# A change to a kernel

A Trainium2 kernel in raw Bass. Each change is traced through the code before it is run; then its result is given, and at the end why.

## The inputs

From the reference program:

~~~python
kernel_name = 'mk_cond_seq_d2_seqx_r8_9f6b7b'
~~~

The reference program's inputs, by name, type and shape:

~~~text
x: float32 [128, 32, 128]
cond_1024: float32 [128, 128]
L0_cond_Wqkv: float32 [128, 384]
L0_cond_bqkv: float32 [384]
L0_cond_Wproj: float32 [128, 128]
L0_cond_bproj: float32 [128]
L0_cond_W1: float32 [128, 512]
L0_cond_b1: float32 [512]
L0_cond_W2: float32 [512, 128]
L0_cond_b2: float32 [128]
L0_cond_Wt: float32 [128, 768]
L0_cond_bt: float32 [768]
L0_cond_g1: float32 [128]
L0_cond_be1: float32 [128]
L0_cond_g2: float32 [128]
L0_cond_be2: float32 [128]
L1_cond_norm1_w: float32 [128]
L1_cond_film1_w: float32 [128, 256]
L1_cond_film1_b: float32 [256]
L1_cond_q_w: float32 [128, 128]
L1_cond_q_b: float32 [128]
L1_cond_k_w: float32 [128, 128]
L1_cond_k_b: float32 [128]
L1_cond_v_w: float32 [128, 128]
L1_cond_v_b: float32 [128]
L1_cond_proj_w: float32 [128, 128]
L1_cond_proj_b: float32 [128]
L1_cond_norm2_w: float32 [128]
L1_cond_film2_w: float32 [128, 256]
L1_cond_film2_b: float32 [256]
L1_cond_mlp_w1: float32 [128, 512]
L1_cond_mlp_b1: float32 [512]
L1_cond_mlp_w2: float32 [512, 128]
L1_cond_mlp_b2: float32 [128]
~~~

## The kernel

This version passes the check below. Parts that the changes do not touch are left out, as marked.

~~~python
from contextlib import ExitStack
import concourse.bass as bass
from concourse import mybir
F32 = mybir.dt.float32
ALU = mybir.AluOpType
ACT = mybir.ActivationFunctionType
AX_X = mybir.AxisListType.X
P = 128
D = 128
NB = 128
L = 32
H, HD = 16, 8
FF = 512
NC = FF // P
TB = P // L
NT = NB * L // P
TG = 4
NG = NT // TG
GB = TG * TB
GN = TG * P
HQ = 4
VW = HD + 1
OW = H * VW
SCALE0 = HD ** -0.5
SCALE1 = D ** -0.5
W_NAMES = [("Wt", 6 * D), ("film1", 2 * D), ("film2", 2 * D), ("Wproj", D), ("v1", D), ("proj1", D),
           ("Wqkv", 3 * D), ("W1_0", FF), ("W2_0", FF), ("q1", D), ("k1", D), ("W1_1", FF), ("W2_1", FF)]
W_AT, W_ALL = {}, 0
# ... lines 29 to 31 left out
C_NAMES = [("bt", 6), ("g1", 1), ("be1", 1), ("g2", 1), ("be2", 1), ("bq", 1), ("bk", 1), ("bv", 1), ("b1_0", NC),
           ("n1", 1), ("n2", 1), ("f1b", 2), ("f2b", 2), ("q1b", 1), ("k1b", 1), ("v1b", 1), ("b1_1", NC)]
C_AT, C_ALL = {}, 0
# ... lines 35 to 37 left out
R_NAMES = ["gate0", "gate1", "bproj0", "b2_0", "bproj1", "b2_1"]
def build(nc, x, cond, weights, columns, rows, out):
    with ExitStack() as ctx:
        def sb(name, shape):
            return ctx.enter_context(nc.sbuf_tensor(name, shape, F32))
        def sem(name):
            return ctx.enter_context(nc.semaphore(name))
        gates_d = nc.dram_tensor("gates_scratch", [TB, 2, NT, D], F32, kind="Internal").ap()
        values_d = nc.dram_tensor("values_scratch", [2, P, TG * OW], F32, kind="Internal").ap()
        X = sb("X", [P, NT, D])
        gate = sb("gate", [P, 2, NT, D])
        W = sb("W", [P, W_ALL])
# ... lines 50 to 53 left out
        A, B = sb("A", [D, 4 * NB]), sb("B", [D, 4 * NB])
# ... lines 55 to 63 left out
        xhat = sb("xhat", [P, 2, GN])
        hA, h = sb("hA", [P, 2, GN]), sb("h", [P, 2, GN])
        Qs, Ks = sb("Qs", [P, 2, GN]), sb("Ks", [P, 2, GN])
        Vs = sb("Vs", [P, 2, TG * OW])
        Kx = sb("Kx", [P, 2, HQ, GN])
        Vx = sb("Vx", [P, 2, HQ, GB * HQ * VW])
        smax = sb("smax", [P, 2, TB * HQ])
        Sc = sb("Sc", [P, GN])
        Ss = sb("Ss", [P, 2, 2, GN])
        PT = sb("PT", [P, 2, GN])
        Ss1, St1 = sb("Ss1", [P, 2, P]), sb("St1", [P, 2, 2 * P])
        rden, On, OTs = sb("rden", [P, 2, 2 * H]), sb("On", [P, 2, GN]), sb("OTs", [P, 2, GN])
        xg, yG, gb = sb("xg", [P, 2, GN]), sb("yG", [P, GN]), sb("gb", [P, GN])
        max1, den1, rden1 = sb("max1", [P, TG]), sb("den1", [P, TG]), sb("rden1", [P, TG])
        ssq, squares = sb("ssq", [P, 2, TG]), sb("squares", [P, TG, D])
        gT = Kx
        bank = [ctx.enter_context(nc.psum_tensor(f"bank{i}", [P, 512], F32)) for i in range(8)]
        hT_ps, y_ps = bank[0], bank[1]
        x_in = [sem(f"x_in{i}") for i in range(5)]
        cond_in, col_in, row_in, wt_in, wrest_in, wmlp_in = (sem(n) for n in ("cond_in", "col_in", "row_in", "wt_in", "wrest_in", "wmlp_in"))
        consts_ready, zeros_ready = sem("consts_ready"), sem("zeros_ready")
        exp_c, dve_pre = sem("exp_c"), sem("dve_pre")
        condT_ready, ct_ready = sem("condT_ready"), sem("ct_ready")
        film_ready, gate_ready, ab_ready = sem("film_ready"), sem("gate_ready"), sem("ab_ready")
        gates_stored = sem("gates_stored")
        gates_in = [sem(f"gates_in{i}") for i in range(2)]
        fold_ready, fold_copied, rows_ready = sem("fold_ready"), sem("fold_copied"), sem("rows_ready")
        stats_done, mv_done, v_ready, rstd_ready = sem("stats_done"), sem("mv_done"), sem("v_ready"), sem("rstd_ready")
        pool_chain, dve_chain = sem("pool_chain"), sem("dve_chain")
        xhat_ready, hT_ready, hA_ready, h_ready = (
            sem(n) for n in ("xhat_ready", "hT_ready", "hA_ready", "h_ready"))
        gb_ready, xg_ready, y_ready, y_used, x_updated = (
            sem(n) for n in ("gb_ready", "xg_ready", "y_ready", "y_used", "x_updated"))
        q_ready, k_ready, v0_ready = sem("q_ready"), sem("k_ready"), sem("v0_ready")
        q_moved, k_moved, v_moved, k_placed = (sem(n) for n in ("q_moved", "k_moved", "v_moved", "k_placed"))
        k_spread = [sem(f"k_spread{i}") for i in range(2)]
        v_stored = [sem(f"v_stored{i}") for i in range(2)]
        v_spread = [sem(f"v_spread{i}") for i in range(2)]
        s_ready, s_copied, pv_done = sem("s_ready"), sem("s_copied"), sem("pv_done")
        smax_ready = [sem(f"smax_ready{i}") for i in range(2)]
        s_shifted = [sem(f"s_shifted{i}") for i in range(2)]
        st_ready = [sem(f"st_ready{i}") for i in range(2)]
        pt_ready = [sem(f"pt_ready{i}") for i in range(2)]
        rden_ready, o_used, ot_ready, ot_moved = (sem(n) for n in ("rden_ready", "o_used", "ot_ready", "ot_moved"))
        qkv1_ready, qk1_moved, v1_moved, s1_ready, max1_ready, s1_used, p1_ready, den1_ready, rden1_ready, p1_scaled, pt1_ready, ssq_ready = (
            sem(n) for n in ("qkv1_ready", "qk1_moved", "v1_moved", "s1_ready", "max1_ready", "s1_used", "p1_ready", "den1_ready",
                             "rden1_ready", "p1_scaled", "pt1_ready", "ssq_ready"))
        u_ready, g_ready = sem("u_ready"), sem("g_ready")
        out_done = sem("out_done")
        def w(name, i=0, n=D):
            at = W_AT[name][0] + i * n
            return W[:, at:at + n]
        def c(name, i=0):
            at = C_AT[name][0] + i
            return col[:, at:at + 1]
        def r(name):
            return row[:, R_NAMES.index(name), :]
        def by_tile(ap):
            return ap.rearrange("p (t d) -> p t d", t=TG)
        def by_seq(ap):
            return ap.rearrange("p (b t) -> p b t", t=L)
        def over_keys(ap):
            return ap.unsqueeze(2).broadcast_to([P, TG, L])
        def wait(eng, s, n):
            if not isinstance(n, int) or n > 0:
                eng.wait_ge(s, n)
        def group_steps(eng, step, first=1, turns=3):
            for g in range(first):
                step(g, g % 2)
            with eng.Fori(0, turns) as i:
                step(i * 2 + first, first % 2)
                step(i * 2 + first + 1, (first + 1) % 2)
            for g in range(first + 2 * turns, NG):
                step(g, g % 2)
        def known(g, low, high):
            return not isinstance(g, int) or low <= g < high
        def x_group(gg):
            if isinstance(gg, int):
                g = gg % NG
                return slice(g * TG, (g + 1) * TG)
            return bass.ds(((gg) % NG) * TG, TG)
        def x_tile(gg, t):
            if isinstance(gg, int):
                return slice((gg % NG) * TG + t, (gg % NG) * TG + t + 1)
            return bass.ds((gg % NG) * TG + t, 1)
        def seqs(gg):
            if isinstance(gg, int):
                return slice(gg * GB, (gg + 1) * GB)
            return bass.ds(gg * GB, GB)
        def of_half(half):
            return range(half * GB // 2, (half + 1) * GB // 2)
        def slot(b):
            return b % (GB // 2) // 2
        def rows_at(b, a):
            return L * ((a + b % 2 * 2) % HQ)
        def at_v(b, a):
            return (b % TB * TG + b // TB) * HQ * VW + a * VW
        def ot_bank(g):
            return bank[1] if isinstance(g, int) and g == NG - 1 else bank[3]
        def y0_bank(g):
            return y_ps if isinstance(g, int) and g == NG - 1 else hT_ps
        def one(gg):
            return slice(gg, gg + 1) if isinstance(gg, int) else bass.ds(gg, 1)
        block = ctx.enter_context(nc.Block())
        @block.sync
        def _(sp):
            xv = x.rearrange("(i p) d -> p i d", p=P)
            ov = out.rearrange("(i p) d -> p i d", p=P)
            sp.dma_start(c_tok[:, :], cond).then_inc(cond_in, 16)
            sp.dma_start(X[:, 0:TG, :], xv[:, 0:TG, :]).then_inc(x_in[0], 16)
            lo, hi = W_AT["Wt"][0], W_AT["Wproj"][0]
            sp.dma_start(W[:, lo:hi], weights[:, lo:hi]).then_inc(wt_in, 16)
            for g in range(1, 4):
                sp.dma_start(X[:, TG * g:TG * (g + 1), :], xv[:, TG * g:TG * (g + 1), :]).then_inc(x_in[g], 16)
            sp.dma_start(X[:, 4 * TG:, :], xv[:, 4 * TG:, :]).then_inc(x_in[4], 16)
            def spread_k(g, p):
                sp.wait_ge(k_moved, g + 1)
                sp.wait_ge(s_ready, 2 * g - 2)
                for r in range(HQ):
                    sp.dma_start(Kx[r:P:HQ, p, r, :], Ks[r:P:HQ, p, :]).then_inc(k_spread[p], 16)
            def spread_v(g, p):
                sp.wait_ge(v_moved, g + 1)
                wait(sp, v_spread[p], 16 * HQ * (g // 2))
                sp.dma_start(values_d[p], Vs[:, p, :]).then_inc(v_stored[p], 16)
                sp.wait_ge(v_stored[p], 16 * (g // 2 + 1))
                wait(sp, pv_done, 2 * g - 2)
                src = values_d[p].rearrange("(q m) (r f) -> r m q f", q=TB, r=HQ)
                for r in range(HQ):
                    sp.dma_start(Vx[L * r:L * (r + 1), p, r, :].rearrange("m (q f) -> m q f", q=TB),
                                 src[r]).then_inc(v_spread[p], 16)
            def spread_gates(i, n, pieces):
                size = NT // pieces
                tiles = slice(n * size, (n + 1) * size)
                wait(sp, gates_in[i], 16 * TB * n)
                for b in range(TB):
                    sp.dma_start(gate[L * b:L * (b + 1), i, tiles, :].rearrange("p t d -> p (t d)"),
                                 gates_d[b:b + 1, i, tiles, :].rearrange("o t d -> o (t d)")
                                 .broadcast_to([L, size * D])).then_inc(gates_in[i], 16)
            sp.wait_ge(gate_ready, 1)
            for b in range(TB):
                sp.dma_start(gates_d[b].rearrange("i t d -> t i d"),
                             gate_b[b:NB:TB, :].rearrange("t (i d) -> t i d", i=2)).then_inc(gates_stored, 16)
            sp.wait_ge(zeros_ready, 1)
            spread_v(0, 0)
            sp.wait_ge(gates_stored, 16 * TB)
            spread_gates(0, 0, NG)
            for g in range(1, NG):
# ... lines 211 to 217 left out
            for g in range(NG - 1):
                sp.wait_ge(x_updated, 3 * NG + 2 + g)
                sp.dma_start(ov[:, x_group(g), :], X[:, x_group(g), :]).then_inc(out_done, 16)
            for half in range(2):
                sp.wait_ge(x_updated, 4 * NG + 1 + half)
                tiles = slice(NT - TG + 2 * half, NT - TG + 2 * half + 2)
                sp.dma_start(ov[:, tiles, :], X[:, tiles, :]).then_inc(out_done, 16)
            sp.wait_ge(out_done, 16 * (NG + 1))
        @block.gpsimd
        def _(pool):
# ... lines 228 to 232 left out
            def power(gg, p, skipped=0):
                pool.wait_ge(v_ready, gg + 1)
                wait(pool, xhat_ready, gg - 1)
                pool.tensor_tensor(rstd[:, p, :], v_sb[:, p, :], minus_half[:, :], ALU.pow).then_inc(pool_chain, 1)
                pool.wait_ge(pool_chain, gg + 2 - skipped)
                pool.tensor_tensor(shift[:, p, :], mk[:, p, :], rstd[:, p, :], ALU.mult).then_inc(rstd_ready, 1)
            def add_shift(gg, p, phase=0, g=-1):
                pool.wait_ge(hA_ready, gg + 1)
                if phase == 0:
                    wait(pool, v0_ready, g + 1)
                elif phase == 2:
                    pool.wait_ge(qkv1_ready, 3 * (g + 1))
                else:
                    pool.wait_ge(u_ready, NC * ((phase // 2) * NG + g + 1))
                pool.tensor_tensor(by_seq(h[:, p, :]), by_seq(hA[:, p, :]),
                                   B[:, seqs(gg)].unsqueeze(2).broadcast_to([P, GB, L]), ALU.add).then_inc(h_ready, 1)
            def subtract_max(g, half):
                hh = 2 * g + half
                pool.wait_ge(smax_ready[1], hh + 1)
                wait(pool, st_ready[1], hh - 1)
                pool.tensor_tensor(by_seq(Ss[:, half, 1, :]), by_seq(Sc[:, :]),
                                   smax[:, 1, :].unsqueeze(2).broadcast_to([P, TB * HQ, L]),
                                   ALU.subtract).then_inc(s_shifted[1], 1)
            def keep(phase, g, p):
                gg = phase * NG + g
                bias = r(["bproj0", "b2_0", "bproj1", "b2_1"][phase]).unsqueeze(1).broadcast_to([P, TG, D])
                wait(pool, x_updated, gg)
                if phase < 2:
                    wait(pool, xg_ready, gg)
                    pool.tensor_tensor(by_tile(gb[:, :]), gate[:, phase, x_group(g), :], bias,
                                       ALU.mult).then_inc(gb_ready, 1)
                    pool.wait_ge(gb_ready, gg + 1)
                    pool.tensor_tensor(by_tile(xg[:, p, :]), by_tile(gb[:, :]), X[:, x_group(g), :],
                                       ALU.add).then_inc(xg_ready, 1)
                else:
                    pool.tensor_tensor(by_tile(xg[:, p, :]), X[:, x_group(g), :], bias, ALU.add).then_inc(xg_ready, 1)
            def add_gated(phase, g, p):
                gg = phase * NG + g
                pool.wait_ge(y_used, gg + 2)
                at = x_group(g) if isinstance(g, int) else bass.ds((gg + NG) % NG * TG, TG)
                pool.tensor_tensor(X[:, at, :], by_tile(yG[:, :]), by_tile(xg[:, p, :]), ALU.add).then_inc(x_updated, 1)
            pool.memset(Vx[:, :, :, :], 0.0).then_inc(zeros_ready, 1)
            power(0, 0)
            power(1, 1)
            pool.wait_ge(ab_ready, 1)
            add_shift(0, 0)
            add_shift(1, 1)
            power(2, 0)
            pool.memset(yG[:, :], 0.0).then_inc(x_updated, 1)
            subtract_max(0, 0)
            def attention0(g, p):
                first = isinstance(g, int) and g == 0
                if not first:
                    power(g + 3, 1 - p)
                subtract_max(g, 1)
                add_shift(g + 2, p, 0, g)
                if first:
                    power(3, 1)
                else:
                    pool.wait_ge(gates_in[0], 16 * TB * (g + 1))
                    keep(0, g, p)
                if known(g, 0, NG - 1):
                    subtract_max(g + 1, 0)
                if not first:
                    add_gated(0, g - 1, 1 - p)
                else:
                    for i in range(5):
                        pool.wait_ge(x_in[i], 16)
                    pool.wait_ge(gates_in[0], 16 * TB)
                    pool.wait_ge(rows_ready, 1)
                    keep(0, g, p)
            def scale_rows(gg, p):
                pool.wait_ge(rstd_ready, gg + 1)
                if isinstance(gg, int) and gg == 2 * NG + 3:
                    pool.wait_ge(hT_ready, gg)
                else:
                    pool.wait_ge(hT_ready, gg - 1)
                at = x_group(gg % NG) if isinstance(gg, int) else bass.ds(gg % NG * TG, TG)
                pool.tensor_tensor(by_tile(xhat[:, p, :]), X[:, at, :],
                                   rstd[:, p, :].unsqueeze(2).broadcast_to([P, TG, D]), ALU.mult).then_inc(xhat_ready, 1)
            def power1(gg, p):
                pool.wait_ge(v_ready, gg + 1)
                wait(pool, xhat_ready, gg - 1)
                pool.tensor_tensor(rstd[:, p, :], v_sb[:, p, :], minus_half[:, :], ALU.pow).then_inc(rstd_ready, 1)
            def attention1(g, p):
                if isinstance(g, int) and g == 0:
                    pool.wait_ge(xg_ready, 2 * NG)
                    add_gated(1, 7, 1)
                power1(2 * NG + g + 3, 1 - p)
                scale_rows(2 * NG + g + 3, 1 - p)
                add_shift(2 * NG + g + 2, p, 2, g)
                keep(2, g, p)
            def mlp(phase):
                def step(g, p):
                    gg = phase * NG + g
                    first = isinstance(g, int) and g == 0
                    if phase == 1 and first:
                        power(gg + 3, 1 - p)
                        add_gated(0, 7, 1)
                        pool.wait_ge(gates_in[1], 16 * TB)
                        keep(1, 0, 0)
                        add_shift(gg + 2, p, phase, g)
                        return
                    if phase == 1 or known(g, 0, 6):
                        add_shift(gg + 2, p, phase, g)
                    if phase == 1:
                        power(gg + 3, 1 - p)
                    elif known(g, 0, 5):
                        power(gg + 3, 1 - p, NG)
                    if phase == 1:
                        add_gated(1, g - 1, 1 - p)
                        if p == 0:
                            pool.wait_ge(gates_in[1], 8 * TB * (g + 2))
                    keep(phase, g, p)
                return step
            group_steps(pool, attention0)
            group_steps(pool, mlp(1))
            group_steps(pool, attention1)
            group_steps(pool, mlp(3), turns=2)
        @block.vector
        def _(dve):
            links = [0]
            def link(ins):
                links[0] += 1
                ins.then_inc(dve_pre, 1)
                dve.wait_ge(dve_pre, links[0])
# ... lines 359 to 367 left out
            def row_stats(gg, tiles=range(TG)):
                for t in tiles:
                    last = dve.bn_stats(stats[:, t, :], X[:, x_tile(gg, t), :])
                if tiles[-1] == TG - 1:
                    last.then_inc(stats_done, 1)
            def aggregate(gg, p, layer0=False, skipped=0):
# ... lines 374 to 376 left out
                dve.wait_ge(mv_done, gg + 1 - skipped)
                wait(dve, rstd_ready, gg - 1)
                if layer0:
                    dve.tensor_scalar(mk[:, p, :], mv[:, :, 0], -1.0, None, ALU.mult).then_inc(dve_chain, 1)
                    dve.tensor_scalar(v_sb[:, p, :], mv[:, :, 1], 1e-5, None, ALU.add).then_inc(v_ready, 1)
                    return
                dve.scalar_tensor_tensor(out=sqm[:, :], in0=mv[:, :, 0], scalar=kind[:, 0, one(gg)], in1=mv[:, :, 0],
                                         op0=ALU.mult, op1=ALU.mult).then_inc(dve_chain, 1)
                dve.tensor_scalar(mk[:, p, :], mv[:, :, 0], kind[:, 1, one(gg)], None, ALU.mult)
                dve.wait_ge(dve_chain, gg + 1 - skipped)
                dve.scalar_tensor_tensor(out=v_sb[:, p, :], in0=sqm[:, :], scalar=kind[:, 2, one(gg)], in1=mv[:, :, 1],
                                         op0=ALU.add, op1=ALU.add).then_inc(v_ready, 1)
            def modulate(gg, p, stats_of=None):
                if stats_of is not None:
                    dve.wait_ge(stats_done, stats_of + 1)
                dve.wait_ge(hT_ready, gg + 1)
                wait(dve, h_ready, gg - 1)
                dve.tensor_tensor(by_seq(hA[:, p, :]), by_seq(hT_ps[:, :]),
                                  A[:, seqs(gg)].unsqueeze(2).broadcast_to([P, GB, L]), ALU.mult).then_inc(hA_ready, 1)
            def update(phase, g, p):
                gg = phase * NG + g
                dve.wait_ge(y_ready, gg + 1)
                if phase < 2:
                    dve.wait_ge(x_updated, gg + 1)
                    y = y_ps if phase == 1 else y0_bank(g)
                    dve.tensor_tensor(by_tile(yG[:, :]), by_tile(y[:, :]), gate[:, phase, x_group(g), :],
                                      ALU.mult).then_inc(y_used, 1)
                else:
                    dve.wait_ge(xg_ready, gg + 1)
                    dve.tensor_tensor(X[:, x_group(g), :], by_tile(y_ps[:, :]), by_tile(xg[:, p, :]),
                                      ALU.add).then_inc(x_updated, 1)
            def row_max(g, half, odd):
                hh = 2 * g + half
                if odd:
                    dve.wait_ge(s_copied, hh + 1)
                else:
                    dve.wait_ge(s_ready, hh + 1)
                dve.tensor_reduce(smax[:, odd, :], by_seq(Sc[:, :] if odd else bank[4][:, :]), AX_X,
                                  ALU.max).then_inc(smax_ready[odd], 1)
            def subtract_max(g, half):
                hh = 2 * g + half
                dve.wait_ge(smax_ready[0], hh + 1)
                wait(dve, st_ready[0], hh - 1)
                dve.tensor_tensor(by_seq(Ss[:, half, 0, :]), by_seq(bank[4][:, :]),
                                  smax[:, 0, :].unsqueeze(2).broadcast_to([P, TB * HQ, L]),
                                  ALU.subtract).then_inc(s_shifted[0], 1)
            def shift_scores(g, half):
                row_max(g, half, 0)
                subtract_max(g, half)
                row_max(g, half, 1)
            def place_k(g):
                dve.wait_ge(k_moved, g + 1)
                for r in (0, 1):
                    last = dve.tensor_scalar(Kx[:, g, r, :], Ks[:, g, :], r_mask[:, r:r + 1], None, ALU.mult)
                last.then_inc(k_placed, 1)
            o_bank = bank[6][:, 0:2 * OW].rearrange("p (n w) -> p n w", w=VW)
            def normalise(g, p, half):
                hh = 2 * g + half
                dve.wait_ge(pv_done, hh + 1)
                dve.reciprocal(rden[:, half, :].unsqueeze(2), o_bank[:, :, HD:VW]).then_inc(rden_ready, 1)
                dve.wait_ge(rden_ready, hh + 1)
                dve.tensor_tensor(On[:, p, 2 * P * half:2 * P * (half + 1)].rearrange("p (n d) -> p n d", d=HD),
                                  o_bank[:, :, 0:HD], rden[:, half, :].unsqueeze(2).broadcast_to([P, 2 * H, HD]),
                                  ALU.mult).then_inc(o_used, 1)
            def softmax1(g, p):
                dve.wait_ge(s1_ready, g + 1)
                dve.tensor_reduce(max1[:, :], by_seq(bank[7][:, 0:P]), AX_X, ALU.max).then_inc(max1_ready, 1)
                dve.wait_ge(max1_ready, g + 1)
                dve.tensor_tensor(by_seq(Ss1[:, p, :]), by_seq(bank[7][:, 0:P]), over_keys(max1[:, :]),
                                  ALU.subtract).then_inc(s1_used, 1)
            def normalise1(g, p):
                dve.wait_ge(p1_ready, g + 1)
                dve.tensor_reduce(den1[:, :], by_seq(St1[:, p, 0:P]), AX_X, ALU.add).then_inc(den1_ready, 1)
                dve.wait_ge(den1_ready, g + 1)
                dve.reciprocal(rden1[:, :], den1[:, :]).then_inc(rden1_ready, 1)
                dve.wait_ge(rden1_ready, g + 1)
                dve.tensor_tensor(by_seq(St1[:, p, P:2 * P]), by_seq(St1[:, p, 0:P]), over_keys(rden1[:, :]),
                                  ALU.mult).then_inc(p1_scaled, 1)
                dve.wait_ge(p1_scaled, g + 1)
                if known(g, 2, NG):
                    dve.wait_ge(y_ready, 2 * NG + g - 1)
                dve.transpose(PT[:, p, 0:P], St1[:, p, P:2 * P]).then_inc(pt1_ready, 1)
            def move_v1(g, p):
                dve.wait_ge(qkv1_ready, 3 * g + 3)
                if known(g, 2, NG):
                    dve.wait_ge(y_ready, 2 * NG + g - 1)
                dve.tensor_copy(Vs[:, p, 0:GN], bank[4][:, :]).then_inc(v1_moved, 1)
            def mean_square(gg, p):
                dve.wait_ge(ssq_ready, gg - 2 * NG - 2)
                wait(dve, rstd_ready, gg - 1)
                dve.tensor_scalar(v_sb[:, p, :], ssq[:, p, :], 1.0 / D, 1e-6, ALU.mult, ALU.add).then_inc(v_ready, 1)
            def first_stats(gg):
                dve.wait_ge(x_in[gg], 16)
                row_stats(gg)
                dve.wait_ge(stats_done, gg + 1)
                aggregate(gg, gg % 2, True)
# ... lines 473 to 477 left out
            link(dve.reciprocal(eT[:, :], sT[:, :]))
            dve.tensor_tensor(sT[:, :], cT[:, :], eT[:, :], ALU.mult).then_inc(y_used, 1)
            dve.wait_ge(col_in, 16)
            for n, (name, i) in enumerate((("bt", 1), ("bt", 4), ("f1b", 0), ("f2b", 0))):
                dve.tensor_scalar(one_plus[:, n:n + 1], c(name, i), 1.0, None, ALU.add)
            link(dve.tensor_scalar(q_bias[:, :], c("bq"), SCALE0, None, ALU.mult))
            dve.wait_ge(x_in[1], 16)
            row_stats(1)
            def film0(phase, g_, be, sh):
                dve.wait_ge(film_ready, phase + 1)
                at = slice(phase * NB, (phase + 1) * NB)
                scale_ps = bank[6 + phase][:, NB:2 * NB]
                shift_ps = bank[6 + phase][:, 0:NB]
                link(dve.tensor_scalar(t_mul[:, :], scale_ps, one_plus[:, phase:phase + 1], c(be), ALU.add, ALU.mult))
                dve.tensor_scalar(A[:, at], scale_ps, one_plus[:, phase:phase + 1], c(g_), ALU.add, ALU.mult)
                dve.scalar_tensor_tensor(out=B[:, at], in0=shift_ps, scalar=c("bt", sh), in1=t_mul[:, :],
                                         op0=ALU.add, op1=ALU.add).then_inc(ab_ready, 1)
            dve.wait_ge(stats_done, 2)
            aggregate(1, 1, True)
# ... lines 497 to 501 left out
            dve.tensor_tensor(gate_b[:, 0:D], bank[4][:, 0:D], r("gate0"), ALU.add)
            dve.tensor_tensor(gate_b[:, D:2 * D], bank[4][:, D:2 * D], r("gate1"), ALU.add).then_inc(gate_ready, 1)
            modulate(1, 1)
            film0(1, "g2", "be2", 3)
# ... lines 506 to 509 left out
            def film1():
                dve.wait_ge(film_ready, 3)
                for phase, (n_, f) in ((2, ("n1", "f1b")), (3, ("n2", "f2b"))):
                    at = slice(phase * NB, (phase + 1) * NB)
                    scale_ps = bank[3][:, (2 * phase - 4) * NB:(2 * phase - 3) * NB]
                    shift_ps = bank[3][:, (2 * phase - 3) * NB:(2 * phase - 2) * NB]
                    dve.tensor_scalar(A[:, at], scale_ps, one_plus[:, phase:phase + 1], c(n_), ALU.add, ALU.mult)
                    last = dve.tensor_scalar(B[:, at], shift_ps, c(f, 1), None, ALU.add)
                last.then_inc(ab_ready, 1)
            def attention0(g, p):
# ... lines 520 to 525 left out
                if first:
                    dve.wait_ge(x_in[4], 16)
                    first_stats(3)
                    film1()
                    dve.wait_ge(fold_ready, 1)
                    dve.tensor_copy(vT[:, :], hT_ps[:, 0:D]).then_inc(fold_copied, 1)
                if not last:
                    row_stats(g + 4)
                normalise(g, p, 0)
                if not last:
                    shift_scores(g + 1, 0)
                if not last:
                    dve.wait_ge(stats_done, g + 5)
                if not first:
                    dve.wait_ge(gates_in[0], 16 * TB * g)
                    update(0, g - 1, 1 - p)
                else:
                    dve.wait_ge(fold_ready, 2)
                    dve.tensor_copy(wvp[:, :], hT_ps[:, D:2 * D])
                    dve.tensor_tensor(r("bproj0"), hT_ps[:, 2 * D:3 * D], r("bproj0"), ALU.add)
                    dve.tensor_tensor(r("bproj1"), hT_ps[:, 3 * D:4 * D], r("bproj1"), ALU.add).then_inc(rows_ready, 1)
                if not last:
                    aggregate(g + 4, p, True)
            def mlp(phase):
                def step(g, p):
                    gg = phase * NG + g
                    skipped = 0 if phase == 1 else NG
                    if isinstance(g, int) and g == 0:
                        if phase == 1:
                            normalise(7, 1, 1)
                        else:
                            softmax1(7, 1)
                            update(2, 6, 0)
                            normalise1(7, 1)
                    first = isinstance(g, int) and g == 0
                    if phase < 3 or known(g, 0, 5):
                        row_stats(gg + 3)
                    if first and phase == 1:
                        dve.wait_ge(stats_done, gg + 4)
                        aggregate(gg + 3, 1)
                        update(0, 7, 1)
                        modulate(gg + 2, p)
                    elif phase < 3 or known(g, 0, 5):
                        modulate(gg + 2, p, gg + 3 - skipped)
                        aggregate(gg + 3, 1 - p, False, skipped)
                    elif g < 6:
                        modulate(gg + 2, p)
                    if first and phase == 3:
                        update(2, 7, 1)
                    elif not first:
                        if phase == 1 and p == 1:
                            dve.wait_ge(gates_in[1], 8 * TB * (g + 1))
                        update(phase, g - 1, 1 - p)
                return step
            def attention1(g, p):
                first = isinstance(g, int) and g == 0
                if not first:
                    softmax1(g - 1, 1 - p)
                if known(g, 2, NG):
                    update(2, g - 2, p)
                if not first:
                    normalise1(g - 1, 1 - p)
                move_v1(g, p)
                mean_square(2 * NG + g + 3, 1 - p)
                if first:
                    update(1, 7, 1)
                modulate(2 * NG + g + 2, p)
# ... lines 593 to 595 left out
            group_steps(dve, mlp(3), turns=2)
            dve.wait_ge(xg_ready, 4 * NG)
            for half in range(2):
                dve.wait_ge(y_ready, 4 * NG + half)
                lo, hi = 2 * half, 2 * half + 2
                dve.tensor_tensor(X[:, NT - TG + lo:NT - TG + hi, :], by_tile(bank[6 + half][:, :])[:, lo:hi, :],
                                  by_tile(xg[:, 1, :])[:, lo:hi, :], ALU.add).then_inc(x_updated, 1)
        @block.scalar
        def _(act):
# ... lines 605 to 610 left out
            act.activation(eT[:, :], cT[:, :], ACT.Exp, scale=-1.0).then_inc(exp_c, 1)
            act.dma_start(row[:, :, :], rows.unsqueeze(0).broadcast_to([P, len(R_NAMES), D])).then_inc(row_in, 16)
            def apply(gg, p, tiles=range(TG)):
                if tiles[0] == 0:
                    act.wait_ge(rstd_ready, gg + 1)
                    if isinstance(gg, int) and gg == 3 * NG + 3:
                        act.wait_ge(hT_ready, gg)
                    else:
                        wait(act, hT_ready, gg - 1)
                for t in tiles:
                    last = act.activation(xhat[:, p, P * t:P * (t + 1)], X[:, x_tile(gg, t), :], ACT.Identity,
                                          bias=shift[:, p, t:t + 1], scale=rstd[:, p, t:t + 1])
                if tiles[-1] == TG - 1:
                    last.then_inc(xhat_ready, 1)
            def move_q(g, p):
                act.wait_ge(q_ready, g + 1)
                act.activation(Qs[:, p, :], bank[2][:, :], ACT.Identity, bias=q_bias[:, :], scale=SCALE0).then_inc(q_moved, 1)
            def place_k(g):
                act.wait_ge(k_moved, g + 1)
                for r in (2, 3):
                    last = act.activation(Kx[:, g, r, :], Ks[:, g, :], ACT.Copy, scale=r_mask[:, r:r + 1])
                last.then_inc(k_placed, 1)
            def move_k(g, p):
                act.wait_ge(k_ready, g + 1)
                act.activation(Ks[:, p, :], bank[3][:, :], ACT.Identity, bias=c("bk")).then_inc(k_moved, 1)
            def move_v(g, p):
                act.wait_ge(v0_ready, g + 1)
                vs = Vs[:, p, :].rearrange("p (n w) -> p n w", w=VW)
                act.activation(vs[:, :, 0:HD], bank[2][:, :].rearrange("p (n d) -> p n d", d=HD),
                               ACT.Copy).then_inc(v_moved, 1)
            def copy_scores(g, half):
                act.wait_ge(s_ready, 2 * g + half + 1)
                wait(act, s_shifted[1], 2 * g + half)
                act.activation(Sc[:, :], bank[5][:, :], ACT.Copy).then_inc(s_copied, 1)
            def exps(g, half):
                hh = 2 * g + half
                for odd in range(2):
                    act.wait_ge(st_ready[odd], hh + 1)
                    if odd == 0:
                        wait(act, pv_done, hh)
                    act.activation(PT[:, odd, :], bank[1 + 6 * odd][:, :], ACT.Exp).then_inc(pt_ready[odd], 1)
            def move_o(g, p):
                act.wait_ge(ot_ready, g + 1)
                act.activation(OTs[:, p, :], ot_bank(g)[:, :], ACT.Copy).then_inc(ot_moved, 1)
            def gelus(m, p, chunks=range(NC)):
                for n in chunks:
                    act.wait_ge(u_ready, NC * m + n + 1)
                    bias = c("b1_0" if m_layer[0] == 0 else "b1_1", n)
                    act.activation(gT[:, p, n, :], bank[2 + n][:, :], ACT.Gelu, bias=bias).then_inc(g_ready, 1)
# ... lines 660 to 692 left out
            def mlp(phase):
                def step(g, p):
                    m_layer[0] = phase // 2
                    m = (phase // 2) * NG + g
                    first = isinstance(g, int) and g == 0
                    if first and phase == 3:
                        exps1(7, 1)
                    gelus(m, p, (0, 1))
                    if first and phase == 1:
                        move_o(7, 1)
                    gelus(m, p, (2, 3))
                    if first and phase == 1:
                        apply(NG + 2, 0)
                    if phase < 3 or not isinstance(g, int) or g < 5:
                        apply(phase * NG + g + 3, 1 - p)
                return step
            def exps1(g, p):
                act.wait_ge(s1_used, g + 1)
                if known(g, 2, NG):
                    act.wait_ge(pt1_ready, g - 1)
                act.activation(St1[:, p, 0:P], Ss1[:, p, :], ACT.Exp, scale=SCALE1).then_inc(p1_ready, 1)
            def sum_squares(gg, p, tiles):
                if tiles[0] == 0:
                    act.wait_ge(x_updated, gg - NG + 2)
                    act.wait_ge(v_ready, gg - 1)
                for t in tiles:
                    last = act.activation(squares[:, t, :], X[:, x_tile(gg, t), :], ACT.Square, accum_out=ssq[:, p, t:t + 1])
                if tiles[-1] == TG - 1:
                    last.then_inc(ssq_ready, 1)
            def move_qk1(g, p, which):
                act.wait_ge(qkv1_ready, 3 * g + which + 1)
                if which == 0:
                    act.activation(Qs[:, p, :], bank[2][:, :], ACT.Identity, bias=c("q1b")).then_inc(qk1_moved, 1)
                else:
                    act.activation(Ks[:, p, :], bank[3][:, :], ACT.Identity, bias=c("k1b")).then_inc(qk1_moved, 1)
            def attention1(g, p):
                first = isinstance(g, int) and g == 0
                if not first:
                    exps1(g - 1, 1 - p)
                sum_squares(2 * NG + g + 3, 1 - p, (0, 1))
                move_qk1(g, p, 0)
                move_qk1(g, p, 1)
                sum_squares(2 * NG + g + 3, 1 - p, (2, 3))
# ... lines 736 to 743 left out
            def rows_T(gg, p):
                pe.wait_ge(xhat_ready, gg + 1)
                wait(pe, hA_ready, gg)
                for t in range(TG):
                    last = pe.transpose(hT_ps[:, P * t:P * (t + 1)], xhat[:, p, P * t:P * (t + 1)], ident[:, :])
                last.then_inc(hT_ready, 1)
# ... lines 750 to 762 left out
            def up(phase, g, p, chunks=range(NC)):
                m = (phase // 2) * NG + g
                pe.wait_ge(h_ready, phase * NG + g + 1)
                for n in chunks:
                    wait(pe, g_ready, NC * (m - 1) + n + 1)
                    last = pe.matmul(bank[2 + n][:, :], w(f"W1_{phase // 2}", n), h[:, p, :], start=True, stop=True)
                    last.then_inc(u_ready, 1)
            def queries0(g, p):
                pe.wait_ge(h_ready, g + 1)
                wait(pe, v_moved, g)
                pe.matmul(bank[2][:, :], w("Wqkv", 0), h[:, p, :], start=True, stop=True).then_inc(q_ready, 1)
            def keys0(g, p):
                pe.wait_ge(h_ready, g + 1)
                if isinstance(g, int) and g < 3:
                    wait(pe, k_moved, g)
                else:
                    wait(pe, ot_moved, g - 2)
                pe.matmul(bank[3][:, :], w("Wqkv", 1), h[:, p, :], start=True, stop=True).then_inc(k_ready, 1)
            def values0(g, p):
                pe.wait_ge(q_moved, g + 1)
                to = bank[2][:, :].rearrange("p (r t f) -> p t r f", r=HQ, t=TG)
                for t in range(TG):
                    last = pe.matmul(to[:, t], h[:, p, P * t:P * (t + 1)], w("Wqkv", 2), start=True, stop=True)
                last.then_inc(v0_ready, 1)
            def wait_scores(g, p, half, k):
                hh = 2 * g + half
                wait(pe, s_shifted[0], hh)
                wait(pe, s_copied, hh)
                if half == 0:
                    pe.wait_ge(q_moved, g + 1)
                    if isinstance(g, int) and g < 2:
                        pe.wait_ge(k_placed, 2 * (g + 1))
                    else:
                        pe.wait_ge(k_spread[p], 16 * HQ * k)
            def scores0(p, half):
                for b in of_half(half):
                    for a in range(HQ):
                        rows_of, at = slice(L * a, L * (a + 1)), rows_at(b, a)
                        last = pe.matmul(bank[4 + b % 2][at:at + L, P * slot(b):P * (slot(b) + 1)],
                                         Qs[rows_of, p, L * b:L * (b + 1)], Kx[rows_of, p, :, L * b:L * (b + 1)],
                                         start=True, stop=True)
                last.then_inc(s_ready, 1)
            def scores_T(g, half):
                hh = 2 * g + half
                for odd in range(2):
                    pe.wait_ge(s_shifted[odd], hh + 1)
                    wait(pe, pt_ready[odd], hh)
                    for n in range(GB // 4):
                        at = slice(P * n, P * (n + 1))
                        last = pe.transpose(bank[1 + 6 * odd][:, at], Ss[:, half, odd, at], ident[:, :])
                    last.then_inc(st_ready[odd], 1)
# ... lines 814 to 828 left out
            def output_T(g, p):
                pe.wait_ge(o_used, 2 * g + 2)
                if isinstance(g, int) and g == NG - 1:
                    pe.wait_ge(pt_ready[0], 2 * NG)
                elif isinstance(g, int) and g == NG - 2:
                    pe.wait_ge(k_moved, NG)
                else:
                    pe.wait_ge(k_moved, g + 3)
                for t in range(TG):
                    last = pe.transpose(ot_bank(g)[:, P * t:P * (t + 1)], On[:, p, P * t:P * (t + 1)], ident[:, :])
                last.then_inc(ot_ready, 1)
            def project0(g, p):
                pe.wait_ge(ot_moved, g + 1)
                if not (isinstance(g, int) and g == NG - 1):
                    pe.wait_ge(hA_ready, g + 4)
                for t in range(TG):
                    last = pe.matmul(y0_bank(g)[:, P * t:P * (t + 1)], OTs[:, p, P * t:P * (t + 1)], w("Wproj"),
                                     start=True, stop=True)
                last.then_inc(y_ready, 1)
# ... lines 848 to 855 left out
            def film1():
                pe.wait_ge(k_moved, 2)
                for m, name in enumerate(("film1", "film2")):
                    for n in range(2):
                        last = pe.matmul(bank[3][:, (2 * m + n) * NB:(2 * m + n + 1) * NB], w(name, n), cT[:, :],
                                         start=True, stop=True)
                last.then_inc(film_ready, 1)
            def fold(at):
                if at == 0:
                    pe.wait_ge(hA_ready, 3)
                    pe.transpose(hT_ps[:, 0:D], w("v1"), ident[:, :]).then_inc(fold_ready, 1)
                else:
                    pe.wait_ge(fold_copied, 1)
                    pe.matmul(hT_ps[:, D:2 * D], vT[:, :], w("proj1"), start=True, stop=True)
                    pe.matmul(hT_ps[:, 2 * D:3 * D], c("bv").broadcast_to([D, D]), w("Wproj"), start=True, stop=True)
                    pe.matmul(hT_ps[:, 3 * D:4 * D], c("v1b").broadcast_to([D, D]), w("proj1"), start=True,
                              stop=True).then_inc(fold_ready, 1)
# ... lines 873 to 933 left out
            def qkv1(g, p):
                pe.wait_ge(h_ready, 2 * NG + g + 1)
                wait(pe, qk1_moved, 2 * g)
                pe.matmul(bank[2][:, :], w("q1"), h[:, p, :], start=True, stop=True).then_inc(qkv1_ready, 1)
                pe.matmul(bank[3][:, :], w("k1"), h[:, p, :], start=True, stop=True).then_inc(qkv1_ready, 1)
                wait(pe, v1_moved, g)
                for t in range(TG):
                    last = pe.matmul(bank[4][:, P * t:P * (t + 1)], h[:, p, P * t:P * (t + 1)], wvp[:, :],
                                     start=True, stop=True)
                last.then_inc(qkv1_ready, 1)
            def scores1(g, p):
                pe.wait_ge(qk1_moved, 2 * g + 2)
                wait(pe, s1_used, g)
                for t in range(TG):
                    for b in range(TB):
                        at = slice(P * t + L * b, P * t + L * (b + 1))
                        last = pe.matmul(bank[7][L * b:L * (b + 1), L * t:L * (t + 1)], Qs[:, p, at], Ks[:, p, at],
                                         start=True, stop=True)
                last.then_inc(s1_ready, 1)
            def wait_values1(g):
                pe.wait_ge(pt1_ready, g + 1)
                pe.wait_ge(v1_moved, g + 1)
                pe.wait_ge(x_updated, 2 * NG + g + 1)
            def values1(p):
                for t in range(TG):
                    for b in range(TB):
                        rows_of = slice(L * b, L * (b + 1))
                        last = pe.matmul(y_ps[rows_of, P * t:P * (t + 1)], PT[rows_of, p, L * t:L * (t + 1)],
                                         Vs[rows_of, p, P * t:P * (t + 1)], start=True, stop=True)
                last.then_inc(y_ready, 1)
            def mlp(phase):
                def step(g, p):
                    gg = phase * NG + g
                    first = isinstance(g, int) and g == 0
                    if first and phase == 1:
                        output_T(7, 1)
                        pe.wait_ge(y_used, NG)
                    elif first:
                        pe.wait_ge(v1_moved, NG)
                        up(phase, g, p)
                    elif not (phase == 1 and isinstance(g, int) and g == 1):
                        up(phase, g, p)
                    if first and phase == 1:
                        up(1, 1, 1, (0, 1))
                        project0(7, 1)
                        up(1, 1, 1, (2, 3))
                    if phase < 3 or not isinstance(g, int) or g < 6:
                        rows_T(gg + 2, p)
                    if not first:
                        down(phase, g - 1, 1 - p)
                    elif phase == 3:
                        wait_values1(7)
                        values1(1)
                return step
            def attention1(g, p):
                first = isinstance(g, int) and g == 0
                if first:
                    pe.wait_ge(g_ready, NC * NG)
                qkv1(g, p)
                if first:
                    down(1, 7, 1)
                rows_T(2 * NG + g + 2, p)
                if known(g, 1, NG):
                    wait_values1(g - 1)
                scores1(g, p)
                if known(g, 1, NG):
                    values1(1 - p)
# ... lines 1001 to 1004 left out
def kernel(x, cond_1024, L0_cond_Wqkv, L0_cond_bqkv, L0_cond_Wproj, L0_cond_bproj, L0_cond_W1, L0_cond_b1,
# ... lines 1006 to 1012 left out
    def heads(m, *order):
        return m.reshape(m.shape[:-1] + (HQ, HQ, HD)).transpose(*range(m.ndim - 1), *(m.ndim - 1 + n for n in order)).reshape(m.shape)
    def chunks(m):
        return m.reshape(-1, P, m.shape[-1]).swapaxes(0, 1).reshape(P, -1)
# ... lines 1017 to 1037 left out
    aps = [nc.dram_tensor(n, a.shape, mybir.dt.from_np(a.dtype), kind="ExternalInput").ap() for n, a in arrays.items()]
    out = nc.dram_tensor("out", (NB * L, D), F32, kind="ExternalOutput").ap()
# ... lines 1040 to 1043 left out
~~~

## The check

Each version is built for the chip and then run in the instruction-level simulator with its race detector on. The run must end, and the outputs must be finite and agree with the reference within bounds. A version can fail by a data race, a semaphore race, a deadlock, NaN or inf, wrong values, a read of memory that it has not written, or a refusal by the build. The simulator fills memory that was never written with NaN and refuses most reads of bytes that still belong to an earlier tile. The race detector takes semaphore waits and drains, with what follows from them, as order. Queue order serves between TensorE's matmuls and transposes, except in the row-tile case below; on another engine it does not order a compute instruction's write after an earlier compute instruction's read, whatever the distance. It also counts as data races, when nothing orders them, two engines on one PSUM bank and 32-partition quadrant, reads included; two matmuls from different row tiles of one tiling mode into one bank and quadrant; and two Pool instructions in which different Q7 cores both read or both write the same 16 partitions, the cores being counted from each operand's start partition. A wait on an engine's compute instruction covers its earlier compute instructions. Most reads of SBUF or PSUM bytes last written under another tensor's name are refused, padding included.

## Change 1, to the kernel above

~~~diff
--- before.py
+++ after.py
@@ -73,7 +73,7 @@
         PT = sb("PT", [P, 2, GN])
         Ss1, St1 = sb("Ss1", [P, 2, P]), sb("St1", [P, 2, 2 * P])
         rden, On, OTs = sb("rden", [P, 2, 2 * H]), sb("On", [P, 2, GN]), sb("OTs", [P, 2, GN])
-        xg, yG, gb = sb("xg", [P, 2, GN]), sb("yG", [P, GN]), sb("gb", [P, GN])
+        xg, yG = sb("xg", [P, 2, GN]), sb("yG", [P, GN])
         max1, den1, rden1 = sb("max1", [P, TG]), sb("den1", [P, TG]), sb("rden1", [P, TG])
         ssq, squares = sb("ssq", [P, 2, TG]), sb("squares", [P, TG, D])
         gT = Kx
@@ -92,8 +92,8 @@
         pool_chain, dve_chain = sem("pool_chain"), sem("dve_chain")
         xhat_ready, hT_ready, hA_ready, h_ready = (
             sem(n) for n in ("xhat_ready", "hT_ready", "hA_ready", "h_ready"))
-        gb_ready, xg_ready, y_ready, y_used, x_updated = (
-            sem(n) for n in ("gb_ready", "xg_ready", "y_ready", "y_used", "x_updated"))
+        xg_ready, y_ready, y_used, x_updated = (
+            sem(n) for n in ("xg_ready", "y_ready", "y_used", "x_updated"))
         q_ready, k_ready, v0_ready = sem("q_ready"), sem("k_ready"), sem("v0_ready")
         q_moved, k_moved, v_moved, k_placed = (sem(n) for n in ("q_moved", "k_moved", "v_moved", "k_placed"))
         k_spread = [sem(f"k_spread{i}") for i in range(2)]
@@ -120,6 +120,8 @@
             return row[:, R_NAMES.index(name), :]
         def by_tile(ap):
             return ap.rearrange("p (t d) -> p t d", t=TG)
+        def biases(phase):
+            return r(["bproj0", "b2_0", "bproj1", "b2_1"][phase]).unsqueeze(1).broadcast_to([P, TG, D])
         def by_seq(ap):
             return ap.rearrange("p (b t) -> p b t", t=L)
         def over_keys(ap):
@@ -255,22 +257,15 @@
                                    ALU.subtract).then_inc(s_shifted[1], 1)
             def keep(phase, g, p):
                 gg = phase * NG + g
-                bias = r(["bproj0", "b2_0", "bproj1", "b2_1"][phase]).unsqueeze(1).broadcast_to([P, TG, D])
                 wait(pool, x_updated, gg)
-                if phase < 2:
-                    wait(pool, xg_ready, gg)
-                    pool.tensor_tensor(by_tile(gb[:, :]), gate[:, phase, x_group(g), :], bias,
-                                       ALU.mult).then_inc(gb_ready, 1)
-                    pool.wait_ge(gb_ready, gg + 1)
-                    pool.tensor_tensor(by_tile(xg[:, p, :]), by_tile(gb[:, :]), X[:, x_group(g), :],
-                                       ALU.add).then_inc(xg_ready, 1)
-                else:
-                    pool.tensor_tensor(by_tile(xg[:, p, :]), X[:, x_group(g), :], bias, ALU.add).then_inc(xg_ready, 1)
-            def add_gated(phase, g, p):
+                pool.tensor_tensor(by_tile(xg[:, p, :]), X[:, x_group(g), :], biases(phase), ALU.add).then_inc(xg_ready, 1)
+            def add_gated(phase, g):
                 gg = phase * NG + g
                 pool.wait_ge(y_used, gg + 2)
                 at = x_group(g) if isinstance(g, int) else bass.ds((gg + NG) % NG * TG, TG)
-                pool.tensor_tensor(X[:, at, :], by_tile(yG[:, :]), by_tile(xg[:, p, :]), ALU.add).then_inc(x_updated, 1)
+                pool.tensor_tensor(by_tile(yG[:, :]), by_tile(yG[:, :]), gate[:, phase, at, :], ALU.mult).then_inc(xg_ready, 1)
+                pool.wait_ge(xg_ready, gg + 1)
+                pool.tensor_tensor(X[:, at, :], X[:, at, :], by_tile(yG[:, :]), ALU.add).then_inc(x_updated, 1)
             pool.memset(Vx[:, :, :, :], 0.0).then_inc(zeros_ready, 1)
             power(0, 0)
             power(1, 1)
@@ -288,19 +283,11 @@
                 add_shift(g + 2, p, 0, g)
                 if first:
                     power(3, 1)
-                else:
-                    pool.wait_ge(gates_in[0], 16 * TB * (g + 1))
-                    keep(0, g, p)
                 if known(g, 0, NG - 1):
                     subtract_max(g + 1, 0)
                 if not first:
-                    add_gated(0, g - 1, 1 - p)
-                else:
-                    for i in range(5):
-                        pool.wait_ge(x_in[i], 16)
-                    pool.wait_ge(gates_in[0], 16 * TB)
-                    pool.wait_ge(rows_ready, 1)
-                    keep(0, g, p)
+                    pool.wait_ge(gates_in[0], 16 * TB * g)
+                    add_gated(0, g - 1)
             def scale_rows(gg, p):
                 pool.wait_ge(rstd_ready, gg + 1)
                 if isinstance(gg, int) and gg == 2 * NG + 3:
@@ -316,8 +303,7 @@
                 pool.tensor_tensor(rstd[:, p, :], v_sb[:, p, :], minus_half[:, :], ALU.pow).then_inc(rstd_ready, 1)
             def attention1(g, p):
                 if isinstance(g, int) and g == 0:
-                    pool.wait_ge(xg_ready, 2 * NG)
-                    add_gated(1, 7, 1)
+                    add_gated(1, 7)
                 power1(2 * NG + g + 3, 1 - p)
                 scale_rows(2 * NG + g + 3, 1 - p)
                 add_shift(2 * NG + g + 2, p, 2, g)
@@ -328,9 +314,8 @@
                     first = isinstance(g, int) and g == 0
                     if phase == 1 and first:
                         power(gg + 3, 1 - p)
-                        add_gated(0, 7, 1)
-                        pool.wait_ge(gates_in[1], 16 * TB)
-                        keep(1, 0, 0)
+                        pool.wait_ge(gates_in[0], 16 * TB * NG)
+                        add_gated(0, 7)
                         add_shift(gg + 2, p, phase, g)
                         return
                     if phase == 1 or known(g, 0, 6):
@@ -340,10 +325,11 @@
                     elif known(g, 0, 5):
                         power(gg + 3, 1 - p, NG)
                     if phase == 1:
-                        add_gated(1, g - 1, 1 - p)
-                        if p == 0:
-                            pool.wait_ge(gates_in[1], 8 * TB * (g + 2))
-                    keep(phase, g, p)
+                        if p == 1:
+                            pool.wait_ge(gates_in[1], 8 * TB * (g + 1))
+                        add_gated(1, g - 1)
+                    else:
+                        keep(phase, g, p)
                 return step
             group_steps(pool, attention0)
             group_steps(pool, mlp(1))
@@ -399,8 +385,7 @@
                 if phase < 2:
                     dve.wait_ge(x_updated, gg + 1)
                     y = y_ps if phase == 1 else y0_bank(g)
-                    dve.tensor_tensor(by_tile(yG[:, :]), by_tile(y[:, :]), gate[:, phase, x_group(g), :],
-                                      ALU.mult).then_inc(y_used, 1)
+                    dve.tensor_tensor(by_tile(yG[:, :]), by_tile(y[:, :]), biases(phase), ALU.add).then_inc(y_used, 1)
                 else:
                     dve.wait_ge(xg_ready, gg + 1)
                     dve.tensor_tensor(X[:, x_group(g), :], by_tile(y_ps[:, :]), by_tile(xg[:, p, :]),
@@ -537,7 +522,7 @@
                 if not last:
                     dve.wait_ge(stats_done, g + 5)
                 if not first:
-                    dve.wait_ge(gates_in[0], 16 * TB * g)
+                    dve.wait_ge(rows_ready, 1)
                     update(0, g - 1, 1 - p)
                 else:
                     dve.wait_ge(fold_ready, 2)
@@ -573,8 +558,6 @@
                     if first and phase == 3:
                         update(2, 7, 1)
                     elif not first:
-                        if phase == 1 and p == 1:
-                            dve.wait_ge(gates_in[1], 8 * TB * (g + 1))
                         update(phase, g - 1, 1 - p)
                 return step
             def attention1(g, p):
~~~

### Trace

1. The hunks in order.
- Buffer `gb` is dropped and `xg`, `yG` stay.
- Semaphore `gb_ready` is dropped.
- Helper `biases(phase)` is added over `row`.
- Pool `keep` loses its phase < 2 branch. `add_gated` loses `p`, multiplies `yG` by `gate` in place with an `xg_ready` increment, waits for it, then adds `yG` to `X` in place.
- Pool `attention0` loses `keep(0, ...)` and the waits on `x_in`, `rows_ready` and `gates_in[0]`, and gains `gates_in[0] >= 16*TB*g`.
- Pool `attention1` loses `xg_ready >= 2*NG`.
- Pool `mlp(1)` loses `keep`; its `gates_in` waits move.
- DVE `update` for phases 0 and 1 adds the bias to PSUM `y` instead of multiplying by `gate`.
- DVE waits on `gates_in` go; `rows_ready >= 1` arrives.

2. Arithmetic. Before, X became y\*gate + (gate\*bias + X). Now `yG` = y + bias, then `yG`\*gate, then X + `yG`. These are equal up to fp32 rounding. The phase list picks "bproj0" for phase 0 and "b2_0" for phase 1, as before. Phases 2 and 3 still add X + bias through `keep`.

3. Operands. `update` has one PSUM input (`y`), one SBUF row broadcast to [P, 4, 128], and an fp32 SBUF output, so the limit of one PSUM tensor input per VectorE instruction holds. Pool touches only `yG`, `gate` and `X`, all SBUF, which respects the Trainium skill's PSUM page. Every operand starts at partition 0, so each Q7 core keeps its own 16 partitions. `biases` sits after `r` in `build`, visible to both engine blocks.

4. Counts of `xg_ready`. `add_gated(0, g)` gives 1 to 8: g = 0 to 6 in `attention0` steps 1 to 7, and g = 7 in `mlp(1)` step 0. `add_gated(1, g)` gives 9 to 16: steps 1 to 7 cover g = 0 to 6, and `attention1(0)` covers 7. Each waits for `gg + 1`: 1 first, 5 at gg = 4, 16 last. `keep(2, g)` gives 17 to 24 and `keep(3, g)` 25 to 32. DVE waits `gg + 1` in phases 2 and 3 and finally `4*NG` = 32. All match, and every increment is Pool's.

5. Does the in-place `yG` race with DVE or Pool's next use? `memset(yG)` makes `x_updated` 1. `update(0, 0)` waits for 1, writes `yG`, and raises `y_used` to 2 (the setup gave 1). `add_gated(0, 0)` waits for 2, multiplies, waits on `xg_ready` 1, adds, and makes `x_updated` 2. `update(0, 1)` waits for 2. At gg = 11, DVE waits for 12, which is the memset plus adds 0 to 10; Pool then waits for `y_used` 13. At gg = 15 they are 16 and 17. The multiply reads and writes the same elements in one instruction, and the add's read is covered by `x_updated` before DVE writes again. Pool's next multiply follows that DVE write, so Pool's write after read is ordered as well.

6. Is the add after the multiply ordered on Pool? `pool.wait_ge(xg_ready, gg + 1)` is the completion of precisely that multiply. The chain closes there.

7. Who now orders Pool's first read of X after the loads? The five `x_in` waits left Pool. `add_gated(0, 0)` waits for `y_used >= 2`, from `update(0, 0)` in DVE's `attention0(1)`. DVE's step 0 has `dve.wait_ge(x_in[4], 16)` and `first_stats(3)` waits for `x_in[3]`; the setup waits for `x_in[1]`, and group 0 is X[:, 0:4] from `x_in[0]`. The waits for `x_in[0]` and `x_in[2]` are in left-out lines, but DVE's own `bn_stats` of groups 0 and 2 needs them and precedes those adds. Pool inherits the order through `y_used`.

8. Is `row` ready for DVE? "bproj0" is rewritten by DVE in `attention0(0)` and `rows_ready` rises with the later "bproj1" write. From step 1 DVE waits for `rows_ready >= 1`, which covers the earlier write too. DVE sets it before waiting, so no cycle arises. "b2_0" comes with the same DMA as "gate0", which DVE reads before `gate_ready`. Pool's first row read is now `keep(2, 0)` of "bproj1", after many `y_used` waits that follow `rows_ready`.

9. Gate arrival, phase 0. Pieces are four tiles, 16\*TB = 64 counts each. Step 1 waits for 64 and reads group 0; step 4 waits for 256 and reads group 3; step 7 waits for 448 and reads group 6; `mlp(1)` step 0 waits for 512 and reads group 7. `spread_gates` waits for the earlier piece before issuing, so a full count identifies its DMAs.

10. Gate arrival, phase 1. The old waits, 8\*TB\*(g+2) at even g, imply one piece per two groups. The new ones are at p == 1: step 1 waits for 64 and reads group 0; step 2 reads group 1 of the same piece; step 3 waits for 128 for group 2; step 7 waits for 256 for group 6, and `attention1(0)` reads group 7. The issue lines of `spread_gates(1, ...)` are left out; the removed DVE wait of 8\*TB\*(g+1) for group g-1 used the same figures. No other printed reader of `gate` remains on DVE.

11. Does any removed wait leave X open? `add_gated(1, g)` reads X written by `add_gated(0, g)`; `update(1, g)` waited for `x_updated >= 9 + g`, which covers it. `keep(2, g)` reads group g written by add 8 + g. It waits for `x_updated >= 16 + g`: at g = 0 that covers adds up to 14, and at g = 7 all adds. ACT's and DVE's reads of the old X feed `y_ready` or precede `y_used`, so the write after them is ordered.

12. `xg` is now first written in `keep(2, 0)`, half 0. `keep(2, 2)` waits for `x_updated >= 18`, which is 17 plus `update(2, 0)`, the reader of that half. `update(2, 0)` waits for `xg_ready >= 17`, raised after `add_gated(1, 7)` on Pool. So `x_updated` 17 from Pool is ordered before 18 from DVE.

13. Did Pool's other hazards lean on the removed waits? `power` waits for `xhat_ready >= gg-1`, covering ACT's use, and through `rstd_ready` Pool's own read, of `rstd` two trips back. `add_shift` has its phase wait, `subtract_max` has `st_ready`. Each guard stands alone.

14. Deadlock. `update(0, g-1)` needs the add of the previous step only, and Pool's add needs that update. `add_gated(1, 7)` needs `update(1, 7)`, behind `mean_square(19)`, which wants `rstd_ready` 18, already produced by `power` up to gg = 18 in `mlp(1)`. No update in phases 0 or 1 waits on `xg_ready`. `down` is partly left out, but the semaphores it could use for `y_ps` keep their counts.

15. Forecast: a pass. The riskiest new access is Pool's in-place multiply of `yG` followed by the add. It is closed by `pool.wait_ge(xg_ready, gg + 1)` on one side and by DVE's `x_updated >= gg + 1` on the other. The remaining doubt lies in the left-out SP and PE lines.

Verdict before the run: it passes the check (chance of passing: 90 in 100).

### Result

The version passed the check. It also gave the right result on a Trainium2 chip.

## Why change 1 passed

A near version failed with a data race:

~~~text
RaceCondition: Single-core race (core 0)
READ(gate) without proper synchronization with prior op WRITE(gate) that updates gates_in0 to 464, but this READ only waited on gates_in0 >= 448. The prior op is SDMA packets on HWDGE queue of SP (qSPDynamicHW) engines 0,1,2,3,4,5,6,7,8,9,10,11,12,13,14,15 (#102 on engine 0).
Prior Instruction I-205 :  SP DMACopy wait:S[gates_in0]>=448 out=[dt.float32@gate_set+3584:[[8192, 32], [1, 512]]] in=[dt.float32@gates_scratch_set+3584:[[0, 32], [1, 512]]] queue=qSPDynamicHW mode=Copy oob_is_err=True cce_op=AluOpType.bypass single_packet=False ant_dge_precooked=True  update:S[gates_in0]+=16
[cut]
~~~

From that version to this one:

~~~diff
--- before.py
+++ after.py
@@ -315,4 +315,5 @@
                     if phase == 1 and first:
                         power(gg + 3, 1 - p)
+                        pool.wait_ge(gates_in[0], 16 * TB * NG)
                         add_gated(0, 7)
                         add_shift(gg + 2, p, phase, g)
~~~

The place that breaks most easily is group 7 of phase 0. In `attention0` the new Pool wait is `pool.wait_ge(gates_in[0], 16 * TB * g)`. With TB = 4 it reaches at most 448 at g = 7, which covers the seven pieces for groups 0 to 6. The eighth piece is read one block later by `add_gated(0, 7)` in `mlp(1)`, and `pool.wait_ge(gates_in[0], 16 * TB * NG)` raises the wait to 512 first.

The near version lacks exactly that line. Its message fits: the write I-205 was issued after `gates_in0>=448`, goes to `gate_set+3584` with 512 elements (tile 28 on, since 3584 / 128 = 28, so group 7) and takes the semaphore to 464, while the read had waited only for 448. The printed part of the message does not name the reader; it is likely the multiply of `gate` in `add_gated(0, 7)`.

Before the change, Pool's `keep(0, g, p)` stood behind `16 * TB * (g + 1)`, already 512 at g = 7. The rule, a DMA's data has landed only at its full semaphore count, is in the Trainium skill's DMA page, and the message applies it.

The trace in hindsight. The forecast was right. Step 9 decided it: "`mlp(1)` step 0 waits for 512 and reads group 7". Step 15 named the in-place `yG` multiply as riskiest, whereas the near version broke at the gate arrival.

Step 14 is false in "needs the add of the previous step only": `update` also has `dve.wait_ge(y_ready, gg + 1)`, and in `attention0` `rows_ready` and `stats_done` are waited for first.

Steps 7, 10 and 14 rested partly on left-out lines: the `x_in[0]` and `x_in[2]` waits, the issue of `spread_gates(1, ...)`, and the `down` lines. The pass settles those doubts for the simulator; the separate chip run gave the right result.

To carry over. When the reader of DMA-loaded data moves to a later step or block, recompute the semaphore count needed for each piece. Check the last group, handled outside the loop, for its own wait.
